# A change to a kernel

A Trainium2 kernel in Tile. Each change is traced through the code before it is run; then its result is given, and at the end why.

## The inputs

From the reference program:

~~~python
kernel_name = 'mk_prb_d2_jaxref_r8_9703f1'
~~~

The reference program's inputs, by name, type and shape:

~~~text
L0_attn_x: float32 [4, 256, 512]
L0_attn_Wq_d: float32 [512, 12]
L0_attn_bq_d: float32 [12]
L0_attn_W_qk: float32 [12, 128]
L0_attn_b_qk: float32 [128]
L0_attn_Wkv_d: float32 [512, 4]
L0_attn_bkv_d: float32 [4]
L0_attn_Wv_u: float32 [4, 512]
L0_attn_bv_u: float32 [512]
L0_attn_Wo: float32 [512, 512]
L0_attn_bo: float32 [512]
L0_ffn_W_gate: float16 [1792, 512]
L0_ffn_W_up: float16 [1792, 512]
L0_ffn_W_down: float16 [512, 1792]
L1_attn_in_proj_w: float32 [512, 2048]
L1_attn_conv_w: float32 [1024, 4]
L1_attn_conv_b: float32 [1024]
L1_attn_x_proj_w: float32 [64, 1024]
L1_attn_dt_proj_w: float32 [1024, 32]
L1_attn_dt_bias: float32 [1024]
L1_attn_A_log: float32 [1024, 16]
L1_attn_D_param: float32 [1024]
L1_attn_out_proj_w: float32 [512, 1024]
L1_attn_dt_ln_w: float32 [32]
L1_attn_B_ln_w: float32 [16]
L1_attn_C_ln_w: float32 [16]
L1_ffn_base_W: float32 [512, 512]
L1_ffn_router_W: float32 [8, 512]
L1_ffn_lora_A: float32 [8, 512, 16]
L1_ffn_lora_B: float32 [8, 16, 512]
~~~

## The kernel

This version passes the check below. Parts that the changes do not touch are left out, as marked.

~~~python
from contextlib import ExitStack
import concourse.bass as bass
import concourse.tile as tile
from concourse import mybir
from concourse._compat import with_exitstack
F16 = mybir.dt.float16
F32 = mybir.dt.float32
F32R = mybir.dt.float32r
AF = mybir.ActivationFunctionType
ALU = mybir.AluOpType
AX = mybir.AxisListType
PSUM = bass.MemoryType.PSUM
DRAM = bass.MemoryType.DRAM
P = 128
B, S, D = 4, 256, 512
T = B * S
NTB = T // P
HC = D // P
NH, KVL, QL = 32, 4, 12
M = 1792
MC = M // P
DIN, NST, KC, RK = 1024, 16, 4, 32
DC = DIN // P
NE, LR = 8, 16
NG = 4
LN_EPS = 1e-5
RMS_EPS = 1e-6
C_ID, C_REP, C_MK, C_MQ, C_REV, C_BLK, C_END = 0, 128, 256, 260, 264, 280, 344
V_CW, V_CB, V_DB, V_AL, V_D, V_END = 0, 4, 5, 6, 22, 23
@with_exitstack
def block_kernel(
    ctx: ExitStack,
    tc: tile.TileContext,
    x_d: bass.AP,
# ... lines 35 to 44 left out
    inz_d: bass.AP,
    vec_d: bass.AP,
    xp_d: bass.AP,
    dtw_d: bass.AP,
# ... lines 49 to 54 left out
):
    nc = tc.nc
    mm = nc.tensor.matmul
    ctx.enter_context(tc.manual_schedule())
    keep = ctx.enter_context(tc.tile_pool(name="keep", bufs=1))
    x = keep.tile([P, NTB, D], F32, name="x")
    cst = keep.tile([P, C_END], F32, name="cst")
    def load_block(tb, eng):
        eng.dma_start(x[:, tb, :], x_d[tb * P : (tb + 1) * P, :])
    load_block(0, nc.scalar)
    nc.sync.dma_start(cst, cst_d)
    load_block(1, nc.scalar)
    load_block(2, nc.sync)
    load_block(3, nc.sync)
    ident = cst[:, C_ID : C_ID + P]
    rep = cst[:, C_REP : C_REP + P]
    eps = keep.tile([P, 3], F32, name="eps")
    nc.vector.memset(eps[:, 0:1], LN_EPS)
    nc.vector.memset(eps[:, 1:2], RMS_EPS)
    nc.vector.memset(eps[:, 2:3], -1.0)
    l0 = ctx.enter_context(ExitStack())
    psmm = ctx.enter_context(tc.tile_pool(name="psmm", bufs=3, space=PSUM))
    ps0 = ExitStack()
    pssc = ps0.enter_context(tc.tile_pool(name="pssc", bufs=2, space=PSUM))
    psav = ps0.enter_context(tc.tile_pool(name="psav", bufs=1, space=PSUM))
    att = ExitStack()
    ap1 = att.enter_context(tc.tile_pool(name="att", bufs=1, side="right"))
    wlat = ap1.tile([P, HC, QL + P], F32, name="wlat")
    nc.sync.dma_start(wlat, wlat_d)
    wqk = ap1.tile([QL, 1 + 2 * P], F32, name="wqk")
    nc.sync.dma_start(wqk, wqk_d)
    blat = ap1.tile([P, 3], F32, name="blat")
    nc.sync.dma_start(blat, blat_d)
    mat = l0.enter_context(tc.tile_pool(name="mat", bufs=1))
    m_att = mat.tile([P, 2, D], F32, name="m_att")
    live = {}
    fold = ExitStack()
    make = fold.enter_context(tc.tile_pool(name="fold", bufs=1))
    bo = mat.tile([1, D + P], F32, name="bo")
    idh = ident.rearrange("p (g h r) -> p g h r", g=4, h=4)
    zq = make.tile([P, 4, 4 + P], F32, name="zq")
    nc.gpsimd.memset(zq, 0.0)
    zs = make.tile([40, 4, P], F32, name="zs")
    nc.gpsimd.memset(zs, 0.0)
    zz = make.tile([40, S], F32, name="zz")
    nc.gpsimd.memset(zz, 0.0)
    selq = ap1.tile([P, 4, 4 + P], F32R, name="selq")
    selk = ap1.tile([40, 4, P], F32R, name="selk")
    ks = ap1.tile([40, S], F32R, name="ks")
    mask = ap1.tile([P, 8], F32, name="mask")
    zk = ap1.tile([P, NTB, 56], F32, name="zk")
    nc.gpsimd.memset(zk, 0.0)
    mpl2 = []
    for i in range(2):
        t = ap1.tile([P, 2, 4, 32], F32, name=f"mpl{i}")
        nc.gpsimd.memset(t, 0.0)
        mpl2.append(t)
    def selections():
        zh = zq[:, :, 4:].rearrange("p g (h r) -> p g h r", h=4)
        for r in (0, 8):
            nc.gpsimd.tensor_copy(zh[:, :, :, r : r + 4], idh[:, :, :, 0:4])
        nc.gpsimd.tensor_copy(selq, zq)
        for h4 in range(4):
            for k in range(2):
                nc.gpsimd.tensor_copy(
                    zs[32 * k : 32 * k + 8, h4, 32 * h4 + 8 * k : 32 * h4 + 8 * k + 8].rearrange(
                        "p (a r) -> p a r", a=2
                    ),
                    ident[32 * k : 32 * k + 8, 32 * k : 32 * k + 4].unsqueeze(1)
                    .to_broadcast([8, 2, 4]),
                )
            nc.gpsimd.tensor_copy(
                zs[0:8, h4, 32 * h4 + 16 : 32 * h4 + 24], ident[0:8, 4:5].to_broadcast([8, 8])
            )
        nc.gpsimd.tensor_copy(selk, zs)
        nc.gpsimd.tensor_copy(ks, zz)
    def masks():
        nc.vector.tensor_reduce(
            mask, ident.rearrange("p (h r) -> p r h", h=4)[:, 16:24, :], AX.X, ALU.add
        )
        nc.vector.tensor_scalar_mul(mask, mask, -1.0)
    def fold_load():
        live["wvt"] = ffn.tile([P, 4, P], F32, tag="g", name="wvt", bufs=2)
        nc.sync.dma_start(live["wvt"], wvt_d)
        live["wo"] = ap1.tile([P, 4, D], F32, tag="pe", name="wo", bufs=2)
        nc.sync.dma_start(live["wo"], wo_d)
        nc.sync.dma_start(bo, bo_d)
    def fold_att(hf):
        wvt, wo = live["wvt"], live["wo"]
        pm = psmm.tile([P, D], F32, tag="mm", name="pm")
        for c in range(2):
            mm(pm, lhsT=wvt[:, 2 * hf + c, :], rhs=wo[:, 2 * hf + c, :],
               start=(c == 0), stop=(c == 1 and hf == 1))
        if hf == 0:
            mm(pm, lhsT=bo[:, D : D + P], rhs=bo[:, 0:D], start=False, stop=True)
        nc.scalar.copy(m_att[:, hf, :], pm)
    tok = {}
    def ln_begin(th):
        tok[th] = (
            ap1.tile([P, HC, 512], F32, tag="pe", name="xnT", bufs=2),
            tuple(ffn.tile([P, HC, 512], F32R, tag=f"x{n}", name=f"x{n}") for n in ("hi", "lo")),
            ap1.tile([P, 4, 2], F32, tag="ln_mv", name="mv"),
            ap1.tile([P, 4], F32, tag="ln_rs", name="rs"),
        )
    def ln_stats(th, i):
        mv = tok[th][2]
        st = ap1.tile([P, 6], F32, tag="ln_st", name="st", bufs=2)
        nc.vector.bn_stats(st, x[:, 4 * th + i, :])
        nc.vector.bn_aggr(mv[:, i, :], st)
    def ln_root(th, i, n):
        mv, rs = tok[th][2:]
        nc.scalar.activation(rs[:, i : i + n], mv[:, i : i + n, 1], AF.Sqrt, bias=eps[:, 0:1])
    def ln_scale(th, i, n):
        mv, rs = tok[th][2:]
        nc.vector.reciprocal(rs[:, i : i + n], rs[:, i : i + n])
        for k in range(i, i + n):
            xn = ap1.tile([P, D], F32, tag="ln_xn", name="xn", bufs=2)
            nc.vector.tensor_scalar(
                xn, x[:, 4 * th + k, :], mv[:, k, 0:1], rs[:, k : k + 1], ALU.subtract, ALU.mult
            )
            tok[th, k] = xn
    def ln_turn(th, i):
        xnT, (hi, lo) = tok[th][:2]
        pt = psmm.tile([P, HC, P], F32, tag="mm", name="pt")
        for hc in range(HC):
            nc.tensor.transpose(pt[:, hc, :], tok[th, i][:, hc * P : (hc + 1) * P], ident)
        w = slice(i * P, (i + 1) * P)
        nc.scalar.copy(hi[:, :, w], pt)
        nc.scalar.copy(xnT[:, :, w], pt)
        tok[th, i] = pt
    def ln_rest(th, i):
        hi, lo = tok[th][1]
        w = slice(i * P, (i + 1) * P)
        nc.vector.tensor_tensor(lo[:, :, w], tok[th, i], hi[:, :, w].bitcast(F32), ALU.subtract)
    qs, kms = {}, {}
    def latents(b):
        xnT = tok[b // 2][0][:, :, b % 2 * S : (b % 2 + 1) * S]
        pl = psmm.tile([P, 2, S], F32, tag="mm", name="pl")
        for hc in range(HC):
            mm(pl[:8, 0, :], lhsT=wlat[:, hc, QL : QL + 8], rhs=xnT[:, hc, :],
               start=(hc == 0), stop=(hc == HC - 1))
        kT = ap1.tile([8, S], F32, tag="kT", name="kT")
# ... lines 197 to 200 left out
        pc = psmm.tile([P, 2, S], F32, tag="mm", name="pc")
        for hc in range(HC):
            mm(pc[:QL, 0, :], lhsT=wlat[:, hc, 0:QL], rhs=xnT[:, hc, :],
               start=(hc == 0), stop=(hc == HC - 1))
        cq = ap1.tile([P, 512], F32, tag="rd", name="cq")[:QL, 0:S]
        nc.scalar.activation(cq, pc[:QL, 0, :], AF.Identity, bias=wqk[:, 0:1])
        yield
        km = ap1.tile([P, 4, S], F32R, tag="km", name="km", bufs=2)
        for h in range(2):
            p = psmm.tile([P, 2, S], F32, tag="mm", name="pkm")
# ... lines 211 to 215 left out
        pq = psmm.tile([P, 2, S], F32, tag="mm", name="pq")
        q8 = ap1.tile([P, 2, S], F32, tag="q8", name="q8")
# ... lines 218 to 225 left out
        part = [ap1.tile([P, 2, S], F32R, tag=f"q{n}", name=f"q{n}") for n in ("hi", "lo")]
# ... lines 227 to 229 left out
        pz = psmm.tile([P, 2, 8], F32, tag="mm", name="pz")
# ... lines 231 to 234 left out
        qg = ap1.tile([P, 4, 2, S], F32R, tag="qg", name="qg", bufs=2)
        qs[b] = qg
        for gq in range(4):
            p = psmm.tile([P, 2, S], F32, tag="mm", name="pqg")
# ... lines 239 to 244 left out
    def scores_max(b, j):
        gq, hf, qb = j // 4, j // 2 % 2, j % 2
        sc = pssc.tile([P, 2, 512], F32, tag="sc", name="sc")
        for hp in range(2):
            mm(sc[:, hp, :], lhsT=qs[b][:, gq, hf, qb * P : (qb + 1) * P],
               rhs=kms[b][:, 2 * hp : 2 * hp + 2, :], start=True, stop=True)
        nc.vector.tensor_reduce(
            mpl2[b % 2][:, qb, :, 16 + 2 * gq + hf].rearrange("p (a i) -> p a i", a=2),
            sc.rearrange("p a (i k) -> p a i k", i=2), AX.X, ALU.max,
        )
    def put_max(b):
        pm = psmm.tile([P, S], F32, tag="mm", name="pmT")
# ... lines 257 to 269 left out
    def attend(b, k, t):
        c, h4 = k // 4, k % 4
        if t == 0:
            pes[b, k] = ap1.tile([P, 4, 512], F32, tag="pe", name="pe", bufs=2)
        sc = pssc.tile([P, 2, 512], F32, tag="sc", name="scT")
        for j in range(2):
            mm(sc[:, j, :], lhsT=kms[b][:, h4, c * P : (c + 1) * P], rhs=qs[b][:, 2 * t + j],
               start=True, stop=True)
        nc.scalar.activation(pes[b, k][:, 2 * t : 2 * t + 2, :], sc, AF.Exp)
    def weigh(b, k):
        c, h4 = k // 4, k % 4
        if k == 0:
            avs[b] = psav.tile([P, 2, S], F32, tag="av", name="av")
        for gq in range(4):
            mm(avs[b][32 * gq : 32 * gq + 32].rearrange("p a b -> p (a b)"),
               lhsT=zk[:, 2 * b + c, 24 - 8 * h4 : 56 - 8 * h4], rhs=pes[b, k][:, gq, :],
               start=(c == 0 and h4 == 0), stop=(c == 1 and h4 == 3))
    def normalize(b, ff):
        o8 = ap1.tile([P, 2, S], F32, tag="q8", name="o8")
        nc.scalar.copy(o8, avs[b])
        go(ff, 3)
        pd = psmm.tile([P, 2, S], F32, tag="mm", name="pden")
        mm(pd.rearrange("p a b -> p (a b)"), lhsT=rep, rhs=o8.rearrange("p a b -> p (a b)"),
           start=True, stop=True)
        rd = ap1.tile([P, 2, S], F32, tag="rd", name="rd")
# ... lines 295 to 304 left out
    NW = 2 * MC
    def load_w(i):
        if i < 2 * NW:
            t = ffn.tile([P, HC, P], F32R, tag="wgu", name="wgu", bufs=5)
            nc.gpsimd.dma_start(t, wgu_d[i % NW // 2, :, i % 2])
            wgus[i] = t
    def gate_up(th):
        hi, lo = hids[th]
        xs = tok[th][1]
        for m in range(MC):
            for k in range(2):
# ... lines 316 to 319 left out
                ps = psmm.tile([P, 512], F32, tag="mm", name="pg" if k == 0 else "pu")
# ... lines 321 to 326 left out
                if k == 0:
                    g = ffn.tile([P, 512], F32, tag="g", name="g", bufs=2)
                    nc.scalar.activation(g, ps, AF.Silu)
                else:
                    nc.vector.tensor_tensor(g, g, ps, ALU.mult)
                    nc.gpsimd.tensor_copy(hi[:, m, :], g)
                    nc.vector.tensor_tensor(lo[:, m, :], g, hi[:, m, :].bitcast(F32), ALU.subtract)
                yield
    def down(th, i):
        tb = 4 * th + i
        po = psmm.tile([P, D], F32, tag="mm", name="po")
        for hf in range(2):
            mm(po, lhsT=o8ns[th][:, hf, i * P : (i + 1) * P], rhs=m_att[:, hf, :],
               start=(hf == 0), stop=False)
        yield
        for m in range(MC):
            for j in range(2):
                mm(po, lhsT=hids[th][j][:, m, i * P : (i + 1) * P], rhs=wd[:, m, :],
                   start=False, stop=(m == MC - 1 and j == 1))
            if m < MC - 1:
                yield
        nc.vector.tensor_tensor(x[:, tb, :], x[:, tb, :], po, ALU.add)
        yield
    def go(gen, n=1000):
        for _ in range(n):
            if next(gen, 1) == 1:
                break
    def hidden(th):
        o8ns[th] = hid.tile([P, 2, 512], F32, tag="o8n", name="o8n")
        hids[th] = tuple(
            hid.tile([P, MC, 512], F32R, tag=f"h{n}", name=f"h{n}") for n in ("hi", "lo")
        )
    def attention(b, ff, after, first, step, side=()):
# ... lines 360 to 362 left out
        for k in range(8):
# ... lines 364 to 374 left out
            if side:
                f, *args = side.pop(0)
                f(*args)
        go(ff, 1)
# ... lines 379 to 381 left out
    ffn = att.enter_context(tc.tile_pool(name="ffn", bufs=1, side="right"))
# ... lines 383 to 401 left out
    for tb in range(4, NTB):
        load_block(tb, nc.sync)
    hid = l0.enter_context(tc.tile_pool(name="hid", bufs=1))
    wd = hid.tile([P, MC, D], F32R, name="wd")
    hidden(0)
    ff = gate_up(0)
# ... lines 408 to 412 left out
    for j in range(16):
        scores_max(0, j)
        if j in (4, 8):
            fold_att(j // 8)
            go(ff, 1)
        else:
            go(ff, 2 if j % 3 else 1)
        if j % 2 == 1:
            go(second, 1)
    go(second)
    attention(0, ff, True, 8, 4)
    attention(1, ff, False, 8, 2, [(ln_begin, 1)] + [(ln_stats, 1, i) for i in range(4)]
              + [(ln_root, 1, 0, 4), (ln_scale, 1, 0, 2)])
    go(ff)
    ff = (0 for i in range(4) for _ in down(0, i))
    go(ff, 4)
    for i in range(4):
# ... lines 430 to 447 left out
    ff = gate_up(1)
    attention(2, ff, True, 10, 4)
    attention(3, ff, False, 10, 4)
    go(ff)
    att.close()
    ps0.close()
    w1 = ctx.enter_context(tc.tile_pool(name="w1", bufs=1, side="right"))
    psx = ctx.enter_context(tc.tile_pool(name="psx", bufs=1, space=PSUM))
    psy = ctx.enter_context(tc.tile_pool(name="psy", bufs=1, space=PSUM))
    scr = ctx.enter_context(tc.tile_pool(name="scr", bufs=2, space=DRAM))
    HALF = DC // 2
    NP = DC // 2
    NU = NST // NG
    PER = DC * NU
    xns, xcs, nrms, bcs, sts, dts, szs, rows = {}, {}, {}, {}, {}, {}, {}, {}
    def weights(d, c0):
        t = w1.tile([P, 2, HC, P], F32, tag="w_in", name="w_in", bufs=3)
        nc.sync.dma_start(t, d[:, c0 : c0 + 2])
        return t
    w_of = {}
    w_of["x", 0, 0] = weights(inx_d, 0)
    vec = w1.tile([P, DC, V_END], F32, name="vec")
    nc.sync.dma_start(vec, vec_d)
    w_of["x", 0, 1] = weights(inx_d, 2)
    xpw = w1.tile([P, DC, 64], F32, name="xpw")
    nc.sync.dma_start(xpw, xp_d)
    lnw = w1.tile([64, 1], F32, name="lnw")
    nc.sync.dma_start(lnw, lnw_d)
    dtw = w1.tile([RK, DIN], F32, name="dtw")
    nc.sync.dma_start(dtw, dtw_d)
    w_of["x", 0, 2] = weights(inx_d, 4)
    aneg = w1.tile([P, DC, NST], F32, name="aneg")
    dgs = w1.tile([P, DC, P], F32, name="dgs")
    pads = []
    for i in range(2):
        t = w1.tile([P, 2, KC - 1 + S], F32, name=f"pad{i}")
        nc.gpsimd.memset(t[:, :, 0 : KC - 1], 0.0)
        pads.append(t)
    decay = []
    for i in range(3):
        t = w1.tile([P, NG, S], F32, name=f"decay{i}")
        nc.gpsimd.memset(t[:, :, 0:1], 0.0)
        decay.append(t)
    ysum = [psy.tile([P, S], F32, name=f"ysum{i}") for i in range(2)]
    def odd(b):
        return act if b % 2 else w1
    def exp_set():
        nc.scalar.preload_act_table_set("natural_log_exp_and_others")
    def norm_stats(b):
        mv = w1.tile([P, 2, 2], F32, tag="mv1", name="mv1", bufs=2)
        for i in range(2):
            st = w1.tile([P, 6], F32, tag="st1", name="st1", bufs=2)
            nc.vector.bn_stats(st, x[:, 2 * b + i, :])
            nc.vector.bn_aggr(mv[:, i, :], st)
        rs = w1.tile([P, 2], F32, tag="rsn", name="rsn", bufs=2)
        nc.scalar.activation(rs, mv[:, :, 1], AF.Sqrt, bias=eps[:, 0:1])
        exp_set()
        live["ln", b] = mv, rs
    def norm_scale(b):
        mv, rs = live["ln", b]
        nc.vector.reciprocal(rs, rs)
        sh = w1.tile([P, 2], F32, tag="sh1", name="sh1", bufs=2)
        nc.vector.scalar_tensor_tensor(sh, mv[:, :, 0], -1.0, rs, ALU.mult, ALU.mult)
        out = []
        for i in range(2):
            t = w1.tile([P, D], F32, tag="xnt", name="xnt", bufs=2)
            nc.scalar.activation(t, x[:, 2 * b + i, :], AF.Identity, bias=sh[:, i : i + 1],
                                 scale=rs[:, i : i + 1])
            out.append(t)
        live["xnt", b] = out
    def norm_turn(b, i):
        pt = psmm.tile([P, HC, P], F32, tag="mm", name="pt")
        for hc in range(HC):
            nc.tensor.transpose(pt[:, hc, :], live["xnt", b][i][:, hc * P : (hc + 1) * P], ident)
        live["pt", b, i] = pt
    def norm_copy(b, i):
        if i == 0:
            xns[b] = odd(b).tile([P, HC, S], F32, tag="xn1T", name="xn1T")
        nc.scalar.copy(xns[b][:, :, i * P : (i + 1) * P], live["pt", b, i])
    def px_mm(b, p, i):
        if i == 0:
            live["px", b, p] = psmm.tile([P, 2, S], F32, tag="mm", name="px")
        w, px = w_of["x", b, p], live["px", b, p]
        for hc in range(HC):
            mm(px[:, i, :], lhsT=w[:, i, hc, :], rhs=xns[b][:, hc, :],
               start=(hc == 0), stop=(hc == HC - 1))
    def conv_in(b, p):
        px = live["px", b, p]
        nc.scalar.copy(pads[p % 2][:, :, KC - 1 :], px)
        for i in range(2):
            v = vec[:, 2 * p + i, :]
            nc.scalar.activation(px[:, i, :], px[:, i, :], AF.Identity, bias=v[:, V_CB : V_CB + 1],
                                 scale=v[:, V_CW + KC - 1 : V_CW + KC])
    def conv_taps(b, p):
        if p == 0:
            xcs[b] = odd(b).tile([P, DC, S], F32, tag="xc", name="xc")
        px = live["px", b, p]
        for k in range(KC - 1):
            for i in range(2):
                nc.vector.scalar_tensor_tensor(
                    px[:, i, :] if k < KC - 2 else xcs[b][:, 2 * p + i, :],
                    pads[p % 2][:, i, k : k + S],
                    vec[:, 2 * p + i, V_CW + k : V_CW + k + 1],
                    px[:, i, :], ALU.mult, ALU.add,
                )
    def conv_silu(b, z=None):
        nc.scalar.activation(xcs[b], xcs[b], AF.Silu)
        if z is not None:
            gate_silu(*z)
        else:
            exp_set()
    def pp_mm(b, h):
        if h == 0:
            live["pp"] = psmm.tile([P, 2, S], F32, tag="mm", name="pp")
        for c in range(h * HALF, (h + 1) * HALF):
            mm(live["pp"][:64, 0, :], lhsT=xpw[:, c, :], rhs=xcs[b][:, c, :],
               start=(c == 0), stop=(c == DC - 1))
    def pp_square(b):
        pp = live["pp"]
        sq = w1.tile([64, S], F32, tag="sq", name="sq")
        nc.scalar.activation(sq, pp[:64, 0, :], AF.Square)
        mm(pp[:64, 1, :], lhsT=cst[:64, C_BLK : C_BLK + 64], rhs=sq, start=True, stop=True)
        live["rs"] = w1.tile([64, S], F32, tag="sq", name="rs1")
        nc.scalar.activation(live["rs"], pp[:64, 1, :], AF.Sqrt, bias=eps[:64, 1:2])
        exp_set()
    def pp_norm(b):
        rs = live["rs"]
        nc.vector.reciprocal(rs, rs)
        nrms[b] = w1.tile([64, S], F32, tag="nrm", name="nrm")
        nc.vector.scalar_tensor_tensor(
            nrms[b], live["pp"][:64, 0, :], lnw[:, 0:1], rs, ALU.mult, ALU.mult
        )
        bcs[b] = scr.tile([2 * NST, S], F32, tag="bc", name="bc")
        nc.sync.dma_start(bcs[b], nrms[b][RK:, :])
    def row(b, g, k, pool):
        t = pool.tile([P, NG, S], F32, tag=f"bc{g}{k}", name=f"bc{g}{k}")
        r0 = k * NST + g * NG
        nc.sync.dma_start(t, bcs[b][r0 : r0 + NG, :].partition_broadcast(P))
        rows[b, g, k] = t
    def step_in(b, h, q):
        if q == 0:
            dts[b, h] = w1.tile([P, HALF, S], F32, tag="dt", name="dt", bufs=2)
            live["u"] = w1.tile([P, HALF, S], F32, tag="u", name="u")
        pd = psmm.tile([P, 2, S], F32, tag="mm", name="pdt")
        for i in range(2):
            c = h * HALF + 2 * q + i
            mm(pd[:, i, :], lhsT=dtw[:, c * P : (c + 1) * P], rhs=nrms[b][0:RK, :],
               start=True, stop=True)
        for i in range(2):
            j = 2 * q + i
            db = vec[:, h * HALF + j, V_DB : V_DB + 1]
            nc.scalar.activation(live["u"][:, j, :], pd[:, i, :], AF.Abs, bias=db)
            nc.scalar.activation(dts[b, h][:, j, :], pd[:, i, :], AF.Relu, bias=db)
    def step_exp(b, h, q=slice(0, 4)):
        if q.start == 0:
            live["lw"] = w1.tile([P, HALF, S], F32, tag="lw", name="lw")
            live["e"] = w1.tile([P, HALF, S], F32, tag="e", name="e")
        u, w, e = (live[n][:, q, :] for n in ("u", "lw", "e"))
        nc.scalar.activation(u, u, AF.Exp, scale=-1.0)
        nc.scalar.activation(w, u, AF.Identity, bias=1.0)
        nc.scalar.activation(e, w, AF.Identity, bias=eps[:, 2:3])
        nc.scalar.activation(w, w, AF.Ln)
    def step_out(b, h, q, k):
        s = slice(2 * q, 2 * q + 2)
        e, dt = live["e"][:, s, :], dts[b, h][:, s, :]
        if k == 0:
            nc.gpsimd.tensor_tensor(e, live["u"][:, s, :], e, ALU.subtract)
        elif k == 1:
            nc.gpsimd.tensor_tensor(e, e, live["lw"][:, s, :], ALU.add)
        else:
            nc.gpsimd.tensor_tensor(dt, dt, e, ALU.add)
    def step_x(b, p):
        du = psx.tile([P, 2, S], F32, tag="du", name="du")
        q = 2 * (p % (NP // 2))
        nc.vector.tensor_tensor(
            du, dts[b, p // (NP // 2)][:, q : q + 2, :], xcs[b][:, 2 * p : 2 * p + 2, :], ALU.mult
        )
        live["du", b, p] = du
    def pz_mm(b, p, i):
        if i == 0:
            live["pz", b, p] = psmm.tile([P, 2, S], F32, tag="mm", name="pz1")
        w, pz = w_of["z", b, p], live["pz", b, p]
        for hc in range(HC):
            mm(pz[:, i, :], lhsT=w[:, i, hc, :], rhs=xns[b][:, hc, :],
               start=(hc == 0), stop=(hc == HC - 1))
    def gate_silu(b, h):
        for q in range(2):
            p = h * (NP // 2) + q
            szs[b, p] = act.tile([P, 2, S], F32, tag="sz", name="sz", bufs=4)
            nc.scalar.activation(szs[b, p], live["pz", b, p], AF.Silu)
        exp_set()
    def decays(u):
        b, c, g = u // PER, u % PER // NU, u % NU
        da = decay[u % len(decay)]
        for n in range(NG):
            k = g * NG + n
            nc.scalar.activation(da[:, n, 1:], dts[b, c // HALF][:, c % HALF, 1:], AF.Exp,
                                 scale=aneg[:, c, k : k + 1])
    def scan_in(u):
        b, c, g = u // PER, u % PER // NU, u % NU
        du = live["du", b, c // 2][:, c % 2, :]
        bx = psx.tile([P, NG, S], F32, tag="bx", name="bx")
        nc.vector.tensor_tensor(
            bx, rows[b, g, 0], du.unsqueeze(1).to_broadcast([P, NG, S]), ALU.mult
        )
        live["bx"] = bx
    def scan(u, parts=1):
        b, c, g = u // PER, u % PER // NU, u % NU
        da, bx = decay[u % len(decay)], live["bx"]
        h = act.tile([P, NG, S], F32, tag="h", name="h", bufs=2)
        hc = act.tile([P, NG, S], F32, tag="hc", name="hc", bufs=3)
        for k in range(parts):
            n = slice(k * NG // parts, (k + 1) * NG // parts)
            nc.vector.tensor_tensor_scan(
                h[:, n].rearrange("p n t -> p (n t)"), da[:, n].rearrange("p n t -> p (n t)"),
                bx[:, n].rearrange("p n t -> p (n t)"), 0.0, ALU.mult, ALU.add,
            )
            nc.gpsimd.tensor_tensor(hc[:, n], h[:, n], rows[b, g, 1][:, n], ALU.mult)
        live["hc", u] = hc
    def states_sum(u):
        b, c, g = u // PER, u % PER // NU, u % NU
        y, hc = ysum[c % 2], live.pop(("hc", u))
        for n in range(NG):
            mm(y, lhsT=ident, rhs=hc[:, n, :], start=(g == 0 and n == 0),
               stop=(g == NU - 1 and n == NG - 1))
        if g == 0:
            mm(y, lhsT=dgs[:, c, :], rhs=xcs[b][:, c, :], start=False, stop=False)
    def close_chunk(b, c):
        nc.vector.tensor_tensor(
            xcs[b][:, c, :], ysum[c % 2], szs[b, c // 2][:, c % 2, :], ALU.mult
        )
    def router(b, i):
        if i == 0:
            live["ml"] = act.tile([P, 2, NE + P], F32, tag="ml", name="ml")
        pr = psmm.tile([P, NE + P], F32, tag="mm", name="pr")
        for hc in range(HC):
            mm(pr, lhsT=xns[b][:, hc, i * P : (i + 1) * P], rhs=rl[:, hc, :],
               start=(hc == 0), stop=(hc == HC - 1))
        nc.scalar.copy(live["ml"][:, i, :], pr)
    m1 = w1.tile([P, 2], F32, name="m1")
    b2 = w1.tile([P, 2], F32, name="b2")
    ex = w1.tile([P, 2, NE], F32, name="ex")
    sel2 = w1.tile([P, 2, NE], F32, name="sel2")
    rev = cst[:, C_REV : C_REV + 2 * NE].rearrange("p (i e) -> p i e", e=NE)
    def over(v):
        return v.unsqueeze(2).to_broadcast([P, 2, NE])
    def first_of(out, tmp, val, top):
        nc.vector.tensor_reduce(top, val, AX.X, ALU.max)
        nc.vector.tensor_tensor(tmp, val, over(top), ALU.is_equal)
        nc.vector.tensor_tensor(tmp, tmp, rev, ALU.mult)
        nc.vector.tensor_reduce(m1, tmp, AX.X, ALU.max)
        nc.vector.tensor_tensor(out, tmp, over(m1), ALU.is_equal)
    def route_exp(b):
        lg = live["ml"][:, :, 0:NE]
        nc.vector.tensor_reduce(m1, lg, AX.X, ALU.max)
        nc.vector.tensor_tensor(ex, lg, over(m1), ALU.subtract)
        nc.scalar.activation(ex, ex, AF.Exp)
    def route(b):
        w = psx.tile([P, NG, S], F32, tag="bx", name="w")
# ... lines 707 to 710 left out
        first_of(sel, sel, ex, m2)
        nc.vector.scalar_tensor_tensor(best, sel, -4.0, ex, ALU.mult, ALU.add)
        first_of(sel2, tmp, best, b2)
        nc.vector.tensor_tensor(sel, sel, sel2, ALU.add)
        nc.vector.tensor_tensor(sel, sel, ex, ALU.mult)
        nc.vector.tensor_tensor(m2, m2, b2, ALU.add)
        nc.vector.reciprocal(b2, m2)
        nc.vector.scalar_tensor_tensor(sel, sel, 2.0, over(b2), ALU.mult, ALU.mult)
        mid = act.tile([P, 2, NE, LR], F32, tag="mid", name="mid")
        for i in range(2):
            nc.vector.tensor_tensor(
                mid[:, i], live["ml"][:, i, NE:].rearrange("p (e r) -> p e r", r=LR),
                sel[:, i, :].unsqueeze(2).to_broadcast([P, NE, LR]), ALU.mult,
            )
        live["mid"] = mid
    def expert_turn(b):
        pt = psmm.tile([P, S], F32, tag="mm", name="pt1")
        for i in range(2):
            nc.tensor.transpose(
                pt[:, i * P : (i + 1) * P], live["mid"][:, i].rearrange("p e r -> p (e r)"), ident
            )
        live["mt"] = act.tile([P, S], F32, tag="mt", name="mt")
        nc.scalar.copy(live["mt"], pt)
    def dense(b, i, k):
        if k == 0:
            live["po", b, i] = psmm.tile([P, D], F32, tag="mm", name="po1")
        for hc in (2 * k, 2 * k + 1):
            mm(live["po", b, i], lhsT=xns[b][:, hc, i * P : (i + 1) * P], rhs=bw[:, hc, :],
               start=(hc == 0), stop=False)
    def expert_out(b, i):
        mm(live["po", b, i], lhsT=live["mt"][:, i * P : (i + 1) * P], rhs=lb,
           start=False, stop=False)
    def out_mm(b, i, c):
        mm(live["po", b, i], lhsT=xcs[b][:, c, i * P : (i + 1) * P], rhs=ow[:, c, :],
           start=False, stop=(c == DC - 1))
    def out_x(b, i):
        tb = 2 * b + i
        nc.vector.tensor_tensor(x[:, tb, :], x[:, tb, :], live.pop(("po", b, i)), ALU.add)
        nc.sync.dma_start(out_d[tb * P : (tb + 1) * P, :], x[:, tb, :])
    def load_x(b, p):
        w_of["x", b, p] = weights(inx_d, 2 * p)
    def load_z(b, p):
        w_of["z", b, p] = weights(inz_d, 2 * p)
    norm_stats(0)
    go(down(1, 0))
    norm_scale(0)
    nc.scalar.activation(aneg, vec[:, :, V_AL : V_AL + NST], AF.Exp)
    for i in range(2):
        norm_turn(0, i)
        norm_copy(0, i)
    nc.vector.tensor_scalar_mul(aneg, aneg, -1.0)
    for c in range(DC):
        nc.gpsimd.tensor_scalar(
            dgs[:, c, :], ident, vec[:, c, V_D : V_D + 1], 1.0, ALU.mult, ALU.mult
        )
    for p in range(NP):
# ... lines 767 to 769 left out
        conv_taps(0, p)
        if p == 0:
            load_x(0, 3)
        elif p < 3:
            load_z(0, p - 1)
    conv_silu(0)
    go(down(1, 1))
    pp_mm(0, 0)
    pp_mm(0, 1)
    pp_square(0)
    pp_norm(0)
    go(down(1, 2))
    for q in range(2):
        step_in(0, 0, q)
        step_exp(0, 0, slice(2 * q, 2 * q + 2))
        for k in range(3):
            step_out(0, 0, q, k)
    row(0, 0, 0, w1)
    row(0, 0, 1, w1)
    step_x(0, 0)
    scan_in(0)
    ff = down(1, 3)
    go(ff, MC)
    l0.close()
    act = ctx.enter_context(tc.tile_pool(name="act", bufs=1))
    for g in range(1, NU):
        for k in range(2):
            row(0, g, k, act)
    bw = act.tile([P, HC, D], F32, name="bw")
    rl = act.tile([P, HC, NE + P], F32, name="rl")
    lb = act.tile([P, D], F32, name="lb")
    ow = act.tile([P, DC, D], F32, name="ow")
    nc.sync.dma_start(rl, rl_d)
    nc.sync.dma_start(bw, base_d)
    nc.sync.dma_start(lb, lb_d)
    nc.sync.dma_start(ow, ow_d)
    at = {}
    def put(b, s, f, *a):
        at.setdefault(b * PER + s, []).append((f, a))
    for b in range(B):
        nxt = b + 1
        if b:
            for c in range(DC):
                put(b, c // 2, out_mm, b - 1, 1, c)
            put(b, 5, out_x, b - 1, 1)
            put(b, 3, dense, b - 1, 0, 0)
            put(b, 4, dense, b - 1, 0, 1)
            put(b, 4, expert_out, b - 1, 0)
            for c in range(DC):
                put(b, 5 + c // 2, out_mm, b - 1, 0, c)
            put(b, 10, out_x, b - 1, 0)
        else:
            for p in range(2):
                for i in range(2):
                    put(b, p, pz_mm, b, p, i)
            put(b, 2, gate_silu, b, 0)
        put(b, 1, step_in, b, 1, 0)
        put(b, 2, step_in, b, 1, 1)
        put(b, 3, step_exp, b, 1)
        for q in range(2):
            for k in range(3):
                put(b, 5 + 3 * q + k, step_out, b, 1, q, k)
        put(b, 10, load_z, b, 2)
        put(b, 12, load_z, b, 3)
        for p in (2, 3):
            for i in range(2):
                put(b, 9 + 2 * p + i, pz_mm, b, p, i)
        if nxt == B:
            put(b, 17, gate_silu, b, 1)
        else:
            put(b, 1, norm_stats, nxt)
            put(b, 2, norm_scale, nxt)
            put(b, 5, norm_turn, nxt, 0)
            put(b, 6, norm_copy, nxt, 0)
            put(b, 6, norm_turn, nxt, 1)
            put(b, 7, norm_copy, nxt, 1)
            for p in range(NP):
                put(b, 2 + 2 * p, load_x, nxt, p)
                for i in range(2):
                    put(b, 8 + 2 * p + i, px_mm, nxt, p, i)
                put(b, 10 + 2 * p, conv_in, nxt, p)
                put(b, 11 + 2 * p, conv_taps, nxt, p)
            put(b, 18, conv_silu, nxt, (b, 1))
            put(b, 19, pp_mm, nxt, 0)
            put(b, 20, pp_mm, nxt, 1)
            put(b, 21, pp_square, nxt)
            put(b, 22, pp_norm, nxt)
            put(b, 23, step_in, nxt, 0, 0)
            put(b, 24, step_in, nxt, 0, 1)
            put(b, 24, step_exp, nxt, 0)
            for q in range(2):
                for k in range(3):
                    put(b, 25 + 3 * q + k, step_out, nxt, 0, q, k)
            put(b, 26, load_z, nxt, 0)
            put(b, 28, load_z, nxt, 1)
            for p in range(2):
                for i in range(2):
                    put(b, 28 + 2 * p + i, pz_mm, nxt, p, i)
            put(nxt, 0, gate_silu, nxt, 0)
            for g in range(NU):
                put(b, PER - NU + 1 + g, row, nxt, g, 0, w1 if g == 0 else act)
                put(b, PER - NU + 1 + g, row, nxt, g, 1, w1 if g == 0 else act)
        e = 0 if nxt < B else -14
        put(b, e + 19, router, b, 0)
        put(b, e + 20, router, b, 1)
        put(b, e + 21, route_exp, b)
        put(b, e + 22, route, b)
        put(b, e + 24, expert_turn, b)
        if nxt == B:
            put(b, 18, dense, b, 0, 0)
            put(b, 19, dense, b, 0, 1)
# ... lines 881 to 883 left out
        put(b, e + 27, dense, b, 1, 1)
        put(b, e + 27, expert_out, b, 1)
    total = B * PER
    late = []
    decays(0)
    decays(1)
    for u in range(total + 3):
        if u + 2 < total:
            decays(u + 2)
        for f, a in at.get(u, ()):
            f(*a)
        if u < total:
            if u:
                scan_in(u)
            scan(u, 1 if u < total - 1 else 4)
            if u == 0:
                go(ff)
        if u % (2 * NU) == 2 * NU - 1 and u + 1 < total:
            step_x((u + 1) // PER, (u + 1) % PER // (2 * NU))
        last = u - 3
        if last >= 0 and last % NU == NU - 1:
            c = last % PER // NU
            close_chunk(last // PER, c)
            if last // PER == B - 1:
                late.append(c)
        if late and u >= total - PER + 22:
            c = late.pop(0)
            for i in range(2):
                out_mm(B - 1, i, c)
        if 1 <= u <= total:
            states_sum(u - 1)
    for i in range(2):
# ... lines 916 to 918 left out
def _layout(i):
    import numpy as np
    def f32(shape):
        return np.zeros(shape, np.float32)
    def chunked(w, n=P):
        return w.reshape(-1, n, w.shape[1]).transpose(1, 0, 2)
    row = np.arange(P)
    hh, r, h4 = row // 8, row % 8, (row // 8) % 4
    cst = f32((P, C_END))
    cst[:, C_ID : C_ID + P] = np.eye(P)
# ... lines 929 to 932 left out
    cst[:, C_REV : C_REV + 2 * NE] = np.tile(np.arange(NE, 0, -1), 2)[None, :]
    for a, z in ((0, RK), (RK, RK + NST), (RK + NST, RK + 2 * NST)):
        cst[a:z, C_BLK + a : C_BLK + z] = 1.0 / (z - a)
    wlat = f32((D, QL + P))
# ... lines 937 to 958 left out
    wgu = wgu.reshape(2, MC, P, HC, P).transpose(1, 4, 0, 3, 2)
    w_in = i["L1_attn_in_proj_w"].reshape(HC, P, 2, DC, P).transpose(2, 1, 3, 0, 4)
    vec = np.concatenate(
        [i["L1_attn_conv_w"], i["L1_attn_conv_b"][:, None], i["L1_attn_dt_bias"][:, None],
         i["L1_attn_A_log"], i["L1_attn_D_param"][:, None]], axis=1,
    )
    lora_a = i["L1_ffn_lora_A"].transpose(1, 0, 2).reshape(D, NE * LR)
    return {
# ... lines 967 to 977 left out
        "inz": w_in[1],
        "vec": chunked(vec),
        "xp": chunked(i["L1_attn_x_proj_w"].T),
        "dtw": i["L1_attn_dt_proj_w"].T,
# ... lines 982 to 989 left out
def kernel(**inputs):
# ... lines 991 to 993 left out
    laid = _layout({k: np.asarray(v) for k, v in inputs.items()})
    nc = bacc.Bacc("TRN2", target_bir_lowering=False, num_devices=1)
    arrays, args = {}, []
    for name, a in laid.items():
        a = np.ascontiguousarray(a)
        arrays[f"in_{name}"] = a
        args.append(
            nc.dram_tensor(f"in_{name}", a.shape, mybir.dt.from_np(a.dtype), kind="ExternalInput").ap()
        )
    args.append(nc.dram_tensor("out_0", (T, D), F32, kind="ExternalOutput").ap())
# ... lines 1004 to 1008 left out
~~~

## The check

Each version is built for the chip and then run in the instruction-level simulator with its race detector on. The run must end, and the outputs must be finite and agree with the reference within bounds. A version can fail by a data race, a semaphore race, a deadlock, NaN or inf, wrong values, a read of memory that it has not written, or a refusal by the build. The simulator fills memory that was never written with NaN and refuses most reads of bytes that still belong to an earlier tile. Tile gives a tile its slot at its first write; tiles of one tag take their slots in the order in which the code first writes them, while other ready work may be reordered; a deadlock over slots is found when the kernel is built.

## Change 1, to the kernel above

~~~diff
--- before.py
+++ after.py
@@ -23,6 +23,7 @@
 DC = DIN // P
 NE, LR = 8, 16
 NG = 4
+NB = P // NG
 LN_EPS = 1e-5
 RMS_EPS = 1e-6
 C_ID, C_REP, C_MK, C_MQ, C_REV, C_BLK, C_END = 0, 128, 256, 260, 264, 280, 344
@@ -454,12 +455,13 @@
     w1 = ctx.enter_context(tc.tile_pool(name="w1", bufs=1, side="right"))
     psx = ctx.enter_context(tc.tile_pool(name="psx", bufs=1, space=PSUM))
     psy = ctx.enter_context(tc.tile_pool(name="psy", bufs=1, space=PSUM))
-    scr = ctx.enter_context(tc.tile_pool(name="scr", bufs=2, space=DRAM))
+    psb = ctx.enter_context(tc.tile_pool(name="psb", bufs=1, space=PSUM))
+    scr = ctx.enter_context(tc.tile_pool(name="scr", bufs=4, space=DRAM))
     HALF = DC // 2
     NP = DC // 2
     NU = NST // NG
     PER = DC * NU
-    xns, xcs, nrms, bcs, sts, dts, szs, rows = {}, {}, {}, {}, {}, {}, {}, {}
+    xns, xcs, nrms, dts, szs, crows = {}, {}, {}, {}, {}, {}
     def weights(d, c0):
         t = w1.tile([P, 2, HC, P], F32, tag="w_in", name="w_in", bufs=3)
         nc.sync.dma_start(t, d[:, c0 : c0 + 2])
@@ -476,7 +478,21 @@
     dtw = w1.tile([RK, DIN], F32, name="dtw")
     nc.sync.dma_start(dtw, dtw_d)
     w_of["x", 0, 2] = weights(inx_d, 4)
-    aneg = w1.tile([P, DC, NST], F32, name="aneg")
+    al = w1.tile([P, DC, NG, NST], F32, tag="u", name="al")
+    for n in range(NG):
+        for k in range(NG):
+            nc.sync.dma_start(
+                al[n * NB : (n + 1) * NB, :, k, :],
+                vec_d[k * NB : (k + 1) * NB, :, V_AL : V_AL + NST],
+            )
+    aneg = w1.tile([P, DC, NG, NU], F32, name="aneg")
+    stack = w1.tile([P, NB], F32, name="stack")
+    bcsel = w1.tile([64, 2, NU, P], F32, name="bcsel")
+    nc.vector.tensor_copy(
+        bcsel.rearrange("p k g (n j) -> p (k g n) j", n=NG),
+        ident[0:64, RK : RK + 2 * NST].unsqueeze(2).to_broadcast([64, 2 * NST, NB]),
+    )
+    nc.vector.tensor_reduce(stack, ident.rearrange("p (n j) -> p j n", n=NG), AX.X, ALU.add)
     dgs = w1.tile([P, DC, P], F32, name="dgs")
     pads = []
     for i in range(2):
@@ -484,11 +500,14 @@
         nc.gpsimd.memset(t[:, :, 0 : KC - 1], 0.0)
         pads.append(t)
     decay = []
-    for i in range(3):
-        t = w1.tile([P, NG, S], F32, name=f"decay{i}")
+    def decay_tile(pool):
+        t = pool.tile([P, NG, S], F32, name=f"decay{len(decay)}")
         nc.gpsimd.memset(t[:, :, 0:1], 0.0)
         decay.append(t)
-    ysum = [psy.tile([P, S], F32, name=f"ysum{i}") for i in range(2)]
+    decay_tile(w1)
+    decay_tile(w1)
+    ysum = psy.tile([P, S], F32, name="ysum")
+    brow = psb.tile([P, NU, S], F32, name="brow")
     def odd(b):
         return act if b % 2 else w1
     def exp_set():
@@ -577,16 +596,19 @@
         nc.vector.scalar_tensor_tensor(
             nrms[b], live["pp"][:64, 0, :], lnw[:, 0:1], rs, ALU.mult, ALU.mult
         )
-        bcs[b] = scr.tile([2 * NST, S], F32, tag="bc", name="bc")
-        nc.sync.dma_start(bcs[b], nrms[b][RK:, :])
-    def row(b, g, k, pool):
-        t = pool.tile([P, NG, S], F32, tag=f"bc{g}{k}", name=f"bc{g}{k}")
-        r0 = k * NST + g * NG
-        nc.sync.dma_start(t, bcs[b][r0 : r0 + NG, :].partition_broadcast(P))
-        rows[b, g, k] = t
+    def b_rows(b, i):
+        for g in (2 * i, 2 * i + 1):
+            mm(brow[:, g, :], lhsT=bcsel[:, 0, g, :], rhs=nrms[b], start=True, stop=True)
+    def c_rows(b, i):
+        pc = psmm.tile([P, 2, S], F32, tag="mm", name="pcr")
+        for j in range(2):
+            mm(pc[:, j, :], lhsT=bcsel[:, 1, 2 * i + j, :], rhs=nrms[b], start=True, stop=True)
+        if i == 0:
+            crows[b] = odd(b).tile([P, NU, S], F32, tag="cr", name="cr")
+        nc.scalar.copy(crows[b][:, 2 * i : 2 * i + 2, :], pc)
     def step_in(b, h, q):
         if q == 0:
-            dts[b, h] = w1.tile([P, HALF, S], F32, tag="dt", name="dt", bufs=2)
+            dts[b, h] = odd(h).tile([P, HALF, S], F32, tag="dt", name="dt")
             live["u"] = w1.tile([P, HALF, S], F32, tag="u", name="u")
         pd = psmm.tile([P, 2, S], F32, tag="mm", name="pdt")
         for i in range(2):
@@ -616,13 +638,23 @@
             nc.gpsimd.tensor_tensor(e, e, live["lw"][:, s, :], ALU.add)
         else:
             nc.gpsimd.tensor_tensor(dt, dt, e, ALU.add)
+            send("dt", b, 2 * h + q, dt)
     def step_x(b, p):
-        du = psx.tile([P, 2, S], F32, tag="du", name="du")
+        du = w1.tile([P, 2, S], F32, tag="xnt", name="du", bufs=2)
         q = 2 * (p % (NP // 2))
-        nc.vector.tensor_tensor(
+        nc.gpsimd.tensor_tensor(
             du, dts[b, p // (NP // 2)][:, q : q + 2, :], xcs[b][:, 2 * p : 2 * p + 2, :], ALU.mult
         )
-        live["du", b, p] = du
+        send("du", b, p, du)
+    def send(n, b, p, t):
+        live[n, b, p] = scr.tile([2, P, S], F32, tag=n, name=f"{n}d")
+        nc.sync.dma_start(live[n, b, p].rearrange("c p t -> p c t"), t)
+    def spread(n, b, c):
+        t = w1.tile([P, NG, S], F32, tag=f"{n}s", name=f"{n}s", bufs=2)
+        src = live[n, b, c // 2][c % 2].rearrange("(k j) t -> j k t", k=NG)
+        for i in range(NG):
+            nc.sync.dma_start(t[i * NB : (i + 1) * NB], src)
+        live[n + "s", b, c] = t
     def pz_mm(b, p, i):
         if i == 0:
             live["pz", b, p] = psmm.tile([P, 2, S], F32, tag="mm", name="pz1")
@@ -639,16 +671,14 @@
     def decays(u):
         b, c, g = u // PER, u % PER // NU, u % NU
         da = decay[u % len(decay)]
-        for n in range(NG):
-            k = g * NG + n
-            nc.scalar.activation(da[:, n, 1:], dts[b, c // HALF][:, c % HALF, 1:], AF.Exp,
-                                 scale=aneg[:, c, k : k + 1])
+        for k in range(NG):
+            nc.scalar.activation(da[:, k, 1:], live["dts", b, c][:, k, 1:], AF.Exp,
+                                 scale=aneg[:, c, k, g : g + 1])
     def scan_in(u):
         b, c, g = u // PER, u % PER // NU, u % NU
-        du = live["du", b, c // 2][:, c % 2, :]
         bx = psx.tile([P, NG, S], F32, tag="bx", name="bx")
         nc.vector.tensor_tensor(
-            bx, rows[b, g, 0], du.unsqueeze(1).to_broadcast([P, NG, S]), ALU.mult
+            bx, brow[:, g, :].unsqueeze(1).to_broadcast([P, NG, S]), live["dus", b, c], ALU.mult
         )
         live["bx"] = bx
     def scan(u, parts=1):
@@ -662,19 +692,22 @@
                 h[:, n].rearrange("p n t -> p (n t)"), da[:, n].rearrange("p n t -> p (n t)"),
                 bx[:, n].rearrange("p n t -> p (n t)"), 0.0, ALU.mult, ALU.add,
             )
-            nc.gpsimd.tensor_tensor(hc[:, n], h[:, n], rows[b, g, 1][:, n], ALU.mult)
+            nc.gpsimd.tensor_tensor(
+                hc[:, n], h[:, n],
+                crows[b][:, g, :].unsqueeze(1).to_broadcast([P, NG // parts, S]), ALU.mult,
+            )
         live["hc", u] = hc
     def states_sum(u):
         b, c, g = u // PER, u % PER // NU, u % NU
-        y, hc = ysum[c % 2], live.pop(("hc", u))
-        for n in range(NG):
-            mm(y, lhsT=ident, rhs=hc[:, n, :], start=(g == 0 and n == 0),
-               stop=(g == NU - 1 and n == NG - 1))
+        hc = live.pop(("hc", u))
         if g == 0:
-            mm(y, lhsT=dgs[:, c, :], rhs=xcs[b][:, c, :], start=False, stop=False)
+            mm(ysum, lhsT=dgs[:, c, :], rhs=xcs[b][:, c, :], start=True, stop=False)
+        for k in range(NG):
+            mm(ysum[k * NB : (k + 1) * NB, :], lhsT=stack, rhs=hc[:, k, :],
+               start=False, stop=(g == NU - 1))
     def close_chunk(b, c):
         nc.vector.tensor_tensor(
-            xcs[b][:, c, :], ysum[c % 2], szs[b, c // 2][:, c % 2, :], ALU.mult
+            xcs[b][:, c, :], ysum, szs[b, c // 2][:, c % 2, :], ALU.mult
         )
     def router(b, i):
         if i == 0:
@@ -752,9 +785,14 @@
     def load_z(b, p):
         w_of["z", b, p] = weights(inz_d, 2 * p)
     norm_stats(0)
-    go(down(1, 0))
+    ff = down(1, 0)
+    go(ff, 8)
     norm_scale(0)
-    nc.scalar.activation(aneg, vec[:, :, V_AL : V_AL + NST], AF.Exp)
+    for n in range(NG):
+        w = slice(n * NB, (n + 1) * NB)
+        nc.scalar.activation(
+            aneg[w], al[w].rearrange("p c k (g n) -> p c k g n", n=NG)[:, :, :, :, n], AF.Exp
+        )
     for i in range(2):
         norm_turn(0, i)
         norm_copy(0, i)
@@ -773,28 +811,30 @@
         elif p < 3:
             load_z(0, p - 1)
     conv_silu(0)
-    go(down(1, 1))
+    go(ff)
     pp_mm(0, 0)
     pp_mm(0, 1)
     pp_square(0)
     pp_norm(0)
-    go(down(1, 2))
+    go(down(1, 1))
     for q in range(2):
         step_in(0, 0, q)
         step_exp(0, 0, slice(2 * q, 2 * q + 2))
         for k in range(3):
             step_out(0, 0, q, k)
-    row(0, 0, 0, w1)
-    row(0, 0, 1, w1)
-    step_x(0, 0)
+        spread("dt", 0, q)
+        step_x(0, q)
+        spread("du", 0, q)
+    for i in range(2):
+        b_rows(0, i)
+        c_rows(0, i)
+    go(down(1, 2))
     scan_in(0)
     ff = down(1, 3)
     go(ff, MC)
     l0.close()
     act = ctx.enter_context(tc.tile_pool(name="act", bufs=1))
-    for g in range(1, NU):
-        for k in range(2):
-            row(0, g, k, act)
+    decay_tile(act)
     bw = act.tile([P, HC, D], F32, name="bw")
     rl = act.tile([P, HC, NE + P], F32, name="rl")
     lb = act.tile([P, D], F32, name="lb")
@@ -829,6 +869,11 @@
         for q in range(2):
             for k in range(3):
                 put(b, 5 + 3 * q + k, step_out, b, 1, q, k)
+        for p in (2, 3):
+            put(b, 3 * p + 2, step_x, b, p)
+        for c in range(2, DC):
+            put(b, 4 * c - 6, spread, "dt", b, c)
+            put(b, 4 * c - 4, spread, "du", b, c)
         put(b, 10, load_z, b, 2)
         put(b, 12, load_z, b, 3)
         for p in (2, 3):
@@ -866,9 +911,16 @@
                 for i in range(2):
                     put(b, 28 + 2 * p + i, pz_mm, nxt, p, i)
             put(nxt, 0, gate_silu, nxt, 0)
-            for g in range(NU):
-                put(b, PER - NU + 1 + g, row, nxt, g, 0, w1 if g == 0 else act)
-                put(b, PER - NU + 1 + g, row, nxt, g, 1, w1 if g == 0 else act)
+            put(b, 28, spread, "dt", nxt, 0)
+            put(b, 28, step_x, nxt, 0)
+            put(b, 29, spread, "du", nxt, 0)
+            put(b, 25, c_rows, nxt, 0)
+            put(b, 25, c_rows, nxt, 1)
+            put(b, 30, b_rows, nxt, 0)
+            put(b, 31, spread, "dt", nxt, 1)
+            put(b, 31, step_x, nxt, 1)
+            put(nxt, 0, b_rows, nxt, 1)
+            put(nxt, 0, spread, "du", nxt, 1)
         e = 0 if nxt < B else -14
         put(b, e + 19, router, b, 0)
         put(b, e + 20, router, b, 1)
@@ -887,7 +939,7 @@
     late = []
     decays(0)
     decays(1)
-    for u in range(total + 3):
+    for u in range(total + 2):
         if u + 2 < total:
             decays(u + 2)
         for f, a in at.get(u, ()):
@@ -898,9 +950,7 @@
             scan(u, 1 if u < total - 1 else 4)
             if u == 0:
                 go(ff)
-        if u % (2 * NU) == 2 * NU - 1 and u + 1 < total:
-            step_x((u + 1) // PER, (u + 1) % PER // (2 * NU))
-        last = u - 3
+        last = u - 2
         if last >= 0 and last % NU == NU - 1:
             c = last % PER // NU
             close_chunk(last // PER, c)
~~~

### Trace

1. The diff, in order.
 - `NB = 32`.
 - A new pool `psb`; `scr` goes to 4 buffers; the dicts `bcs`, `sts`, `rows` go and `crows` comes.
 - `al` (tag `u`), `aneg` as `[P, DC, NG, NU]`, and the constants `stack` and `bcsel`.
 - Two `decay` tiles in `w1` and a third in `act`; one `ysum` bank and one `brow`.
 - `row` becomes `b_rows` and `c_rows`; `dt` is one buffer in each of `w1` and `act`.
 - `step_x` moves to Pool and SBUF (tag `xnt`); `send` and `spread` go through DRAM.
 - `decays`, `scan_in`, `scan`, `states_sum` and `close_chunk` take the new layout.
 - The prelude interleaves `down`; schedule entries move; the tail shortens by one trip.

2. Layout. `spread` writes `t[i * NB : (i + 1) * NB]` from `"(k j) t -> j k t"`, so partition 32n+j, free k holds channel 32k+j, repeated for n=0..3. `al` loads `vec_d[k * NB : ...]` to rows 32n+j, column k, the same map. `aneg[w]` takes state 4g+n from `(g n)`. The old index was `k = g * NG + n`. These agree.

3. Do `bcsel` and `stack` select correctly? `"p k g (n j) -> p (k g n) j"` is filled from `ident[0:64, 32:64]`, so column (k,g,n,j) is one at row 32+16k+4g+n. With k=0 these are rows 32..47 (B), and with k=1 rows 48..63 (C), as in the removed `r0 = k * NST + g * NG` after `RK`. `stack[p, j]` is one where p%32=j. Then `ysum[32k+j]` sums the four n for channel 32k+j, the natural layout of `dgs` and `xcs`.

4. `ysum` accumulation. At g=0 the `dgs` matmul with `start=True` covers all 128 partitions, which overwrites and sets the bits; the 32-partition matmuls add onto that. No second start comes until the next chunk. The Trainium skill's PSUM page says such a start clears the bank over the quadrants written, and the single group here needs exactly that.

5. One `ysum` buffer instead of two. Chunk c ends with `states_sum(4c+3)` at u=4c+4. `close_chunk` runs at u=4c+5 since `last = u - 2`, and it stands before `states_sum(4c+4)` in the same trip. The restart follows the read. Final trip: u=total+1 gives last=total-1, chunk 7, inside `range(total + 2)`. `late` pops chunks 0,1,2,3,4,5 at steps 22..27, then 6 at 29 and 7 at 33. All eight get out.

6. PSUM banks: psmm 3, `bx` 4096 bytes = 2, `ysum` 1, `brow` 4096 bytes = 2, total 8. The old total was also 8 (`du` 1, `bx` 2, two `ysum`). It fits exactly.

7. `brow` has one copy; can a new batch overwrite it early? `b_rows(nxt, 0)` at step 30 writes g=0,1 (first bank), whose last readers are `scan_in` 28 and 29. `b_rows(nxt, 1)` at step 32 writes g=2,3, last read at 30 and 31. `scan_in(32)` comes after and reads g=0. The start for g=1 clears the bits of its bank, not the finished data of g=0.

8. Operands. `scan_in` has one PSUM input (`brow`) and one SBUF input (`dus`), as VectorE allows. `step_x` and the `hc` product on Pool touch only SBUF; `crows` is copied out of PSUM by ACT. In the last scan, `NG // parts` is 1, which matches `hc[:, n]`.

9. `dts` slots (2). Decays of chunk c run at trips 4c-2..4c+1. `spread` of dt for c sits at 4c-6 (nxt chunks 0 and 1 at 28 and 31). Chunk c+2 takes the slot at 4c+2, after the last reader at 4c+1. At the boundary: chunk 6 is last read at 25 and replaced at 28; chunk 7 is last read at 29 and replaced at 31; nxt chunk 0 is first read at 30.

10. `dus` slots. `spread` at 4c-4, readers 4c..4c+3, replaced at 4c+4 before that trip's `scan_in`, which reads c+1. Across batches: 29 replaces chunk 6 (last read 27), and 32 replaces chunk 7 (last read 31). No held slot waits on a later reader.

11. Sources exist first? dt pairs of h=1 are sent at 7 and 10 and spread from 10 and 18; du pairs come from `step_x` at 8 and 11, spread from 12 and 20. For nxt: dt pair 0 is sent at 27 and spread at 28; `step_x` at 28, spread at 29; pair 1 is ready at 30, `step_x` at 31. The prelude with q=0,1 reads pair 0 both times (`c // 2`), sent at q=0.

12. Shared tags. `xnt`: du(0,0) and du(0,1), then two norm tiles at step 2 (read by the transposes at 5 and 6), du at 8 and 11, then 28 and 31. Each predecessor's last reader is earlier. `al` is read before `step_in(0,0,0)` takes `u`. `dt` in `w1` is rewritten at 23, after `step_x(b,1)`, which ran in the previous batch; in `act`, rewritten at 1 after step 11. `nrm` is rewritten at 22, while its readers end at step 2. `cr` alternates pools.

13. `po` of `down(1, 0)` is now held through the norm and conv work. Could psmm starve? One of three banks stays taken; `pt` and `px` tiles pass through the other two, freed by ACT and DVE work that does not need `po`. Lines 767 to 769 are left out, so the inner order cannot be seen. Were the slots round robin, px would need `po`'s bank. The passing loop already holds `po1` from about step 27 to step 5 of the next batch, past more than three other tiles, so slots come from a free pool. `c_rows` at step 25 follows the release of `pp` (22) and precedes pz (28).

14. `decay_tile(act)` lies over the closed l0 area while `down(1, 3)` still has its m=13 matmuls (14 calls stop after m=12). Pool's memset may wait for those, and ACT's `decays(2)` too. PE reaches them through only `pz_mm(0,0,*)`, with weights already queued and a psmm bank freed by earlier work, so no cycle forms. `decays(0)` and `decays(1)` use `w1` tiles, and `len(decay)` is 3 by then.

15. SBUF while l0 is open, small tiles rounded to 32 bytes. Left: keep 16384+1376+32=17792; mat 4096+2560=6656; hid 28672+4096+57344=90112; together 114560. `w1`: w_in 12288, vec 736, xpw 2048, dtw 4096, aneg 512, stack 128, bcsel 4096, dgs 4096, pads 4160, decay 8192, xnt 4096, xn1T 4096, xc 8192, sq 1024, nrm 1024, dt 4096, u/lw/e 12288, cr 4096, dts and dus 16384, small tiles 480; total 96128. The sum is 210688 against about 212,800 (the skill's SBUF page gives about 208 KiB usable): about 2,100 bytes spare, with any unseen keep tile unaccounted for. Later, `act` needs about 85 KB, where about 98,900 bytes remain.

16. Weighing. The riskiest new access is the single `ysum` bank; it closes on `last = u - 2` standing ahead of `states_sum(u - 1)`. The narrowest margin is SBUF at about 2,100 bytes, which fits on the printed tiles. No step reached a failure, so the expected result is a pass, with a space refusal as the main remaining way to fail.

Verdict before the run: it passes the check (chance of passing: 86 in 100).

### Result

The version passed the check. It also gave the right result on a Trainium2 chip.

## Why change 1 passed

A near version deadlocked:

~~~text
DeadlockException: Deadlock detected!
Tile pcr_3458 (needed by I-3461, InstMatmult from kernel.py::603) is waiting for a slot of tag 'mm' of pool 'psmm' (bufs=3); all of that tag's slots are held by po1_3356, pz1_3396, pz1_3453.
Tile dts_3584 (needed by I-3585, InstDMACopy from kernel.py::655) is waiting for a slot of tag 'dts' (without tag= or offset=, a tile's tag is its name) of pool 'w1' (bufs=2); all of that tag's slots are held by dts_3401, dts_3483.
If the tiles on a line above must be live at the same time, raise bufs= for their tag or give some of them another tag.
  line 1050, in kernel: with tile.TileContext(nc) as tc:
~~~

From that version to this one:

~~~diff
--- before.py
+++ after.py
@@ -597,10 +597,11 @@
             nrms[b], live["pp"][:64, 0, :], lnw[:, 0:1], rs, ALU.mult, ALU.mult
         )
-    def bc_rows(b, i):
+    def b_rows(b, i):
+        for g in (2 * i, 2 * i + 1):
+            mm(brow[:, g, :], lhsT=bcsel[:, 0, g, :], rhs=nrms[b], start=True, stop=True)
+    def c_rows(b, i):
         pc = psmm.tile([P, 2, S], F32, tag="mm", name="pcr")
-        for k, out in enumerate((brow[:, 2 * i : 2 * i + 2], pc)):
-            for j in range(2):
-                mm(out[:, j, :], lhsT=bcsel[:, k, 2 * i + j, :], rhs=nrms[b],
-                   start=True, stop=True)
+        for j in range(2):
+            mm(pc[:, j, :], lhsT=bcsel[:, 1, 2 * i + j, :], rhs=nrms[b], start=True, stop=True)
         if i == 0:
             crows[b] = odd(b).tile([P, NU, S], F32, tag="cr", name="cr")
@@ -826,5 +827,6 @@
         spread("du", 0, q)
     for i in range(2):
-        bc_rows(0, i)
+        b_rows(0, i)
+        c_rows(0, i)
     go(down(1, 2))
     scan_in(0)
@@ -913,8 +915,10 @@
             put(b, 28, step_x, nxt, 0)
             put(b, 29, spread, "du", nxt, 0)
-            put(b, 30, bc_rows, nxt, 0)
+            put(b, 25, c_rows, nxt, 0)
+            put(b, 25, c_rows, nxt, 1)
+            put(b, 30, b_rows, nxt, 0)
             put(b, 31, spread, "dt", nxt, 1)
             put(b, 31, step_x, nxt, 1)
-            put(nxt, 0, bc_rows, nxt, 1)
+            put(nxt, 0, b_rows, nxt, 1)
             put(nxt, 0, spread, "du", nxt, 1)
         e = 0 if nxt < B else -14
~~~

The place that could most easily have broken is the three-slot `psmm` pool near a batch boundary. `pz_mm` opens one tile at step 28 and a second at step 30. Both are held until `put(nxt, 0, gate_silu, nxt, 0)`. `po1` stays held until `put(b, 5, out_x, b - 1, 1)`. That fills all three slots.

The near version asked for a fourth tile there. `put(b, 30, bc_rows, nxt, 0)` comes after step 30's `pz_mm`, and the message shows `pcr_3458` waiting while `po1_3356`, `pz1_3396` and `pz1_3453` hold every slot. The releases stand behind the wait, likely in program order under `manual_schedule()`: `gate_silu` follows the `crows` copy on ACT, and the matmuls that `out_x` needs follow the stuck one on PE. The `dts` line is likely a consequence, since `decays` also runs on ACT.

The passing version splits off `b_rows`, which writes only `brow` and takes no `psmm` slot, so it can stay at step 30. The part that needs a slot moves to `put(b, 25, c_rows, nxt, 0)`, after `pp_norm` at 22 and before the first `pz1`. Two `pcr` tiles plus `po1` are at most three. The deciding rule, that a tile waits until a slot of its tag is free, comes from the message.

The trace in hindsight. The forecast was right. Step 13 decided it with "precedes pz (28)", but it did not count `po1` and two `pz1` tiles as filling all three slots, so the reason for that placement is only half stated. The recount agrees on eight PSUM banks, about 2,100 bytes spare in SBUF and the `dts` and `dus` trips. Step 13 leaned on the left-out lines inside the conv loop, and its "about step 27" on the left-out start of `dense`. The result settles the doubts over the held `po`, the late `decay` tile in step 14 and the SBUF sum in step 15.

To carry over. When a scheduled step gains a PSUM tile from a shared tag, count the tiles of that tag already live at that step and check whether their releases stand behind the new tile's own matmul or copy.
